# A change to a kernel

A Trainium2 kernel in raw Bass for eight cores. Each change is traced through the code before it is run; then its result is given, and at the end why.

## The inputs

From the reference program:

~~~python
kernel_name = 'mk_sandwich_d1_jaxref_1024_46088b'
def setup_inputs(seed: int = 0):
    np.random.seed(seed)
    _w = jnp.asarray
    def _L0_attn_setup():
        import jax, jax.numpy as jnp
        import numpy as np
        HIDDEN = 1024
        N_HEADS = 16
        HEAD_DIM = HIDDEN // N_HEADS
        WINDOW = 256
        HALF_W = WINDOW // 2
        GLOBAL_TOKENS = (0,)
        def _longformer_mask(seq_len: int) -> jnp.ndarray:
            idx = jnp.arange(seq_len)
            mask = jnp.abs(idx[:, None] - idx[None, :]) <= HALF_W
            for g in GLOBAL_TOKENS:
                if 0 <= g < seq_len:
                    mask = mask.at[g, :].set(True)
                    mask = mask.at[:, g].set(True)
            return mask
        key = jax.random.key(seed)
        ks = jax.random.split(key, 5)
        B, S = (1, 4096)
        scale = 0.02
        return {'x': jax.random.normal(ks[0], (B, S, HIDDEN), dtype=jnp.float32), 'Wq': jax.random.normal(ks[1], (HIDDEN, HIDDEN), dtype=jnp.float32) * scale, 'Wk': jax.random.normal(ks[2], (HIDDEN, HIDDEN), dtype=jnp.float32) * scale, 'Wv': jax.random.normal(ks[3], (HIDDEN, HIDDEN), dtype=jnp.float32) * scale, 'Wo': jax.random.normal(ks[4], (HIDDEN, HIDDEN), dtype=jnp.float32) * scale}
    _L0_attn_in = _L0_attn_setup()
    def _L0_ffn_setup():
        import jax, jax.numpy as jnp
        import numpy as np
        HIDDEN = 1024
        INNER = 4096
        def _weight_quant(w):
            scale = 1.0 / jnp.clip(jnp.mean(jnp.abs(w)), 1e-05)
            wq = jnp.clip(jnp.round(w * scale), -1.0, 1.0) / scale
            return w + jax.lax.stop_gradient(wq - w)
        def _act_quant(x):
            scale = 127.0 / jnp.clip(jnp.max(jnp.abs(x), axis=-1, keepdims=True), 1e-05)
            xq = jnp.clip(jnp.round(x * scale), -128.0, 127.0) / scale
            return x + jax.lax.stop_gradient(xq - x)
        def _bitlinear(x, w):
            return jnp.einsum('bsi,oi->bso', _act_quant(x), _weight_quant(w))
        key = jax.random.key(seed)
        k0, k1, k2, k3 = jax.random.split(key, 4)
        x = jax.random.normal(k0, (4, 2048, HIDDEN), dtype=jnp.float32)
        w_gate = jax.random.normal(k1, (INNER, HIDDEN), dtype=jnp.float32) / np.sqrt(HIDDEN)
        w_up = jax.random.normal(k2, (INNER, HIDDEN), dtype=jnp.float32) / np.sqrt(HIDDEN)
        w_down = jax.random.normal(k3, (HIDDEN, INNER), dtype=jnp.float32) / np.sqrt(INNER)
        return {'x': x, 'w_gate': w_gate, 'w_up': w_up, 'w_down': w_down}
    _L0_ffn_in = _L0_ffn_setup()
    _d = {
        "L0_attn_x": _L0_attn_in["x"],
        "L0_attn_Wq": _L0_attn_in["Wq"],
        "L0_attn_Wk": _L0_attn_in["Wk"],
        "L0_attn_Wv": _L0_attn_in["Wv"],
        "L0_attn_Wo": _L0_attn_in["Wo"],
        "L0_ffn_w_gate": _L0_ffn_in["w_gate"],
        "L0_ffn_w_up": _L0_ffn_in["w_up"],
        "L0_ffn_w_down": _L0_ffn_in["w_down"],
    }
    _x0 = _d["L0_attn_x"]
    _d["L0_attn_x"] = jax.random.normal(jax.random.fold_in(jax.random.key(seed), 1), (32, 2048, 1024), dtype=_x0.dtype)
    del _x0
    return _d
~~~

## The kernel

This version passes the check below. Parts that the changes do not touch are left out, as marked.

~~~python
import numpy as np
from contextlib import ExitStack
import concourse.bass as bass
import concourse.mybir as mybir
from concourse.bass_utils import run_bass_kernel_spmd
F32 = mybir.dt.float32
BF16 = mybir.dt.bfloat16
FP16 = mybir.dt.float16
FP8 = mybir.dt.float8e4
I32 = mybir.dt.int32
AF = mybir.ActivationFunctionType
ALU = mybir.AluOpType
AX = mybir.AxisListType
NCORES = 8
NSEQ = 4
S = 2048
NT = 16
NTILE = NSEQ * NT
H = 1024
HC = 8
NH = 16
INNER = 4096
IC = 32
ICB = 8
EPS = 1e-5
NW = 3
EXPOFF = -12.0
MAGIC = 1536.0
MAGIC23 = 12582912.0
FFN_DIMS = [(H, INNER), (H, INNER), (INNER, H)]
ATT = 5
FIRST = -5
LAST = NTILE + ATT + 1
VP = 132
VW = 8 * VP
def key_tiles(T):
    t = T % NT
    return [(c, T + c - 1) for c in range(3) if 0 <= t + c - 1 < NT]
def is_tile(i):
    return 0 <= i < NTILE
# ... lines 41 to 65 left out
class Plan:
# ... lines 67 to 73 left out
        for key in self.job_at:
# ... lines 75 to 79 left out
    def take(self, *key):
        self.fill[key] = self.n
        self.n += 1
    def unit(self, p, u):
        T = p - ATT
# ... lines 85 to 113 left out
def dma_slot(name, k, slots):
    return name + str((k - 1) % slots), 16 * ((k - 1) // slots + 1)
def k_col(i):
    return 512 * (i // 4 % 3) + 128 * (i % 4)
def q_col(i):
    return 512 * (i // 4 % 2) + 128 * (i % 4)
def bank(h, n):
    return h.work[n % NW]
def tensor_a(t_, h):
    sem, fill = h.sem, h.plan.fill
    seen = set()
    def take(n):
        if n >= NW:
            t_.wait_ge(sem["empty" + str(n % NW)], n // NW)
    def evicted(key):
        if key not in seen:
            seen.add(key)
            n = fill[key]
            t_.wait_ge(sem["empty" + str(n % NW)], n // NW + 1)
    def scores(T, u):
        U = 4 * T + u
# ... lines 135 to 142 left out
        order = [(2 * pr + e, c) for pr in range(2) for c in tiles for e in range(2)]
# ... lines 144 to 152 left out
    def values(T, u):
        U = 4 * T + u
# ... lines 155 to 157 left out
        for _, i in key_tiles(T):
# ... lines 159 to 165 left out
        A = h.A[U % 2]
# ... lines 167 to 180 left out
    def flip(key, src):
        n = fill[key]
        take(n)
        for j in range(4):
            mm = t_.matmul(bank(h, n)[:, 128 * j:128 * (j + 1)],
                           src[:, 128 * j:128 * (j + 1)], h.Ib[:], start=True, stop=True)
        mm.then_inc(sem["fill"], 1)
    def mini_scores(T):
        n = fill["q0s", T]
        t_.wait_ge(sem["q0bd"], T // NT + 1)
        take(n)
        for hc in range(HC):
            kc = 1536 * hc + k_col(T)
            mm = t_.matmul(bank(h, n)[:, 0:16], h.KT[:, kc:kc + 128],
                           h.Q0bd[:, 16 * hc:16 * (hc + 1)],
                           start=(hc == 0), stop=(hc == HC - 1))
        mm.then_inc(sem["fill"], 1)
    def mini_values(T):
        n = fill["q0a", T]
        evicted(("q0s", T))
        take(n)
        for hc in range(HC):
            o = VW * (T % 8) + VP * hc + 2
            t_.matmul(bank(h, n)[:, 2 * hc:2 * hc + 2], h.Vt[:, o:o + 128],
                      h.Aq0[:, 2 * hc:2 * hc + 2], start=True, stop=True)
        t_.matmul(bank(h, n)[:, 16:32], h.onesb[:], h.Aq0[:], start=True,
                  stop=True).then_inc(sem["fill"], 1)
    t_.wait_ge(sem["consts"], 1)
    for p in range(FIRST, LAST + 1):
        T = p - ATT
# ... lines 211 to 305 left out
def vector_a(v, h):
    sem, fill = h.sem, h.plan.fill
    step = 0
    def then(instr):
        nonlocal step
        step += 1
        instr.then_inc(sem["v_step"], 1)
        v.wait_ge(sem["v_step"], step)
    def filled(key):
        n = fill[key]
        v.wait_ge(sem["fill"], n + 1)
        return bank(h, n), sem["empty" + str(n % NW)]
    def stats_x(j):
        q = h.statsA[j % 2]
        ld, val = dma_slot("xld", j + 1, 3)
        v.wait_ge(sem[ld], val)
        v.bn_stats(q[:, 0:6], h.xt[j % 3][:, 0:512])
        then(v.bn_stats(q[:, 6:12], h.xt[j % 3][:, 512:1024]))
        v.bn_aggr(q[:, 12:14], q[:, 0:12]).then_inc(sem["var1"], 1)
    def norm_x(j):
        q = h.statsA[j % 2]
        v.wait_ge(sem["rstd1"], j + 1)
        if j >= 2:
            v.wait_ge(sem["fill"], fill["x", j - 2, 1] + 1)
        v.tensor_scalar(h.xh[j % 2][:], h.xt[j % 3][:], q[:, 12:13], q[:, 15:16],
                        ALU.subtract, ALU.mult).then_inc(sem["xhat"], 1)
    def stats_o(k, key, rows, pj, q):
        for g in range(2):
            n = fill["wo", key, g]
            v.wait_ge(sem["empty" + str(n % NW)], n // NW + 1)
        v.bn_stats(q[0:rows, 0:6], pj[0:rows, 0:512])
        then(v.bn_stats(q[0:rows, 6:12], pj[0:rows, 512:1024]))
        v.bn_aggr(q[0:rows, 12:14], q[0:rows, 0:12]).then_inc(sem["var2"], 1)
    def norm_o(k, rows, pj, q):
        v.wait_ge(sem["rstd2"], k + 1)
        v.tensor_scalar(pj[0:rows, :], pj[0:rows, :], q[0:rows, 12:13], q[0:rows, 15:16],
                        ALU.subtract, ALU.mult).then_inc(sem["y"], 1)
    def mask(T, u):
        U = 4 * T + u
# ... lines 345 to 355 left out
    def norm_av(T, u):
        U = 4 * T + u
        v.wait_ge(sem["valued"], U + 1)
        av = h.AV[:, 0:260].rearrange("p (a b) -> p a b", b=130)
        rc = h.rec[U % 2].rearrange("p (a e) -> p a e", e=2)
        then(v.reciprocal(rc, av[:, :, 0:130:129]))
        v.tensor_tensor(
            h.AO[:, 256 * u:256 * (u + 1)].rearrange("p (a e d) -> p a e d", e=2, d=64),
            av[:, :, 1:129].rearrange("p a (e d) -> p a e d", d=64),
            rc.unsqueeze(3).broadcast_to([128, 2, 2, 64]), ALU.mult,
        ).then_inc(sem["normed"], 1)
    def first_rows(s):
        for e in range(2):
            n = fill["qk", 4 * s, 15]
            v.wait_ge(sem["empty" + str(n % NW)], n // NW + 1)
            if s > 0:
                v.wait_ge(sem["fill"], fill["q0s", NT * s - 1] + 1)
            r = slice(64 * e, 64 * (e + 1))
            q0 = q_col(NT * s)
            cp = v.tensor_copy(h.Q0bd[r, e:e + 127:18], h.QT[r, q0:q0 + 7 * 1024 + 1:1024])
        cp.then_inc(sem["q0bd"], 1)
# ... lines 377 to 394 left out
        ps, empty = filled(("q0a", T))
# ... lines 396 to 410 left out
    for p in range(FIRST, LAST + 1):
        T = p - ATT
        for u in range(4):
# ... lines 414 to 430 left out
            if u >= 2 and is_tile(p + 4):
                j, g = p + 4, u - 2
                ps, empty = filled(("x", j, g))
                v.tensor_copy(
                    h.xhT[j // 4 % 2].rearrange("p (kc i c) -> p kc i c", i=4, c=128)[
                        :, 4 * g:4 * g + 4, j % 4, :],
                    ps.rearrange("p (j c) -> p j c", c=128)).then_inc(empty, 1)
            if u == 2 and is_tile(p + 5):
                norm_x(p + 5)
# ... lines 440 to 451 left out
            if u < 2 and is_tile(p):
                ps, empty = filled(("v", p, u))
                o = VW * (p % 8) + VP * 4 * u
                v.tensor_copy(
                    h.Vt[:, o:o + 4 * VP].rearrange("p (a b) -> p a b", b=VP)[:, :, 2:130],
                    ps.rearrange("p (a b) -> p a b", b=128)).then_inc(empty, 1)
            if u == 3 and p in h.plan.means:
                mi = h.plan.means[p]
# ... lines 460 to 468 left out
def scalar_a(s_, h):
    sem, fill = h.sem, h.plan.fill
    step = 0
    def rstd(q, rows, var, k, done):
        nonlocal step
        s_.wait_ge(sem[var], k + 1)
        step += 1
        s_.activation(q[0:rows, 14:15], q[0:rows, 13:14], AF.Ln,
                      bias=h.c_eps[0:rows, :]).then_inc(sem["s_step"], 1)
        s_.wait_ge(sem["s_step"], step)
        s_.activation(q[0:rows, 15:16], q[0:rows, 14:15], AF.Exp,
                      scale=-0.5).then_inc(sem[done], 1)
    def exps(T, u):
        U = 4 * T + u
        s_.wait_ge(sem["scored"], U + 1)
        a = h.A[U % 2].rearrange("p (e c) -> p e c", e=2)
        ps = h.S.rearrange("p (e c) -> p e c", e=2)[:, :, 0:768]
        if T % NT in (0, NT - 1):
            c = 128 if T % NT == 0 else 0
            a = a.rearrange("p e (h c) -> p e h c", h=2)[:, :, :, c:c + 256]
            ps = ps.rearrange("p e (h c) -> p e h c", h=2)[:, :, :, c:c + 256]
        s_.activation(a, ps, AF.Exp, bias=h.cm12[:]).then_inc(sem["exped"], 1)
    def evict_o(key, k, g, rows, pj):
        n = fill["wo", key, g]
        s_.wait_ge(sem["fill"], n + 1)
        if k >= 2:
            s_.wait_ge(sem["x1"], k - 1)
        s_.activation(pj[0:rows, 512 * g:512 * (g + 1)], bank(h, n)[0:rows, :], AF.Identity,
                      bias=h.czero[0:rows, :]).then_inc(sem["empty" + str(n % NW)], 1)
    s_.wait_ge(sem["consts"], 1)
    for p in range(FIRST, LAST + 1):
        T = p - ATT
        for u in range(4):
            if is_tile(T):
                exps(T, u)
            if u == 0 and is_tile(T) and T % NT >= 2:
                n = fill["s0", T]
                s_.wait_ge(sem["fill"], n + 1)
                s_.activation(h.A0[T % 2][:], bank(h, n)[:, 0:128], AF.Exp,
                              bias=h.cm12[:]).then_inc(sem["empty" + str(n % NW)], 1)
            if u == 2 and is_tile(T):
                n = fill["q0s", T]
                s_.wait_ge(sem["fill"], n + 1)
                s_.activation(h.Aq0[:], bank(h, n)[:, 0:16], AF.Exp,
                              bias=h.cm12[:]).then_inc(sem["empty" + str(n % NW)], 1)
            if u == 0 and is_tile(T - 2):
                rstd(h.statsB[T % 2], 128, "var2", T - 2, "rstd2")
            if u == 1 and is_tile(p + 5):
                rstd(h.statsA[(p + 5) % 2], 128, "var1", p + 5, "rstd1")
            if is_tile(p):
# ... lines 519 to 521 left out
                if c < 8:
                    o = 1536 * c + 512 * (m % 3)
                    s_.activation(h.KT[:, o:o + 512], bank(h, n)[:], AF.Identity,
                                  bias=h.czero[:]).then_inc(sem["empty" + str(n % NW)], 1)
                else:
                    o = 1024 * (c - 8) + 512 * (m % 2)
                    s_.activation(h.QT[:, o:o + 512], bank(h, n)[:], AF.Identity, scale=0.125,
                                  bias=h.czero[:]).then_inc(sem["empty" + str(n % NW)], 1)
            if (p, u) in h.plan.jobs:
                kind, mi, ti = h.plan.jobs[p, u]
# ... lines 532 to 534 left out
                if kind == "abs":
                    s_.wait_ge(sem[ld], val)
                    s_.activation(w[:], w[:], AF.Abs, accum_out=h.sabs[mi][:, ti:ti + 1]
                                  ).then_inc(sem["abs"], 1)
                else:
                    r = h.plan.terns[p, u]
                    s_.wait_ge(sem["rounded"], r + 1)
                    if r >= 2:
                        st, val = dma_slot("wtst", r - 1, 2)
                        s_.wait_ge(sem[st], val)
                    s_.activation(h.wt8[r % 2][:], w[:], AF.Sign, bias=h.cmagic[:],
                                  saturate=False).then_inc(sem["tern"], 1)
# ... lines 547 to 553 left out
def sync_a(q, h):
    sem, plan = h.sem, h.plan
    n_abs = n_tern = 0
    def load_x(j):
        if j >= 3:
            q.wait_ge(sem["xhat"], j - 2)
        ld, _ = dma_slot("xld", j + 1, 3)
        q.dma_start(out=h.xt[j % 3][:],
                    in_=h.xflat[128 * j:128 * (j + 1), :]).then_inc(sem[ld], 16)
    def load_w(k):
        kind, mi, ti = plan.jobs[plan.job_at[k]]
        rows, _ = FFN_DIMS[mi]
        r, cc = ti % (rows // 128), ti // (rows // 128)
        ld, _ = dma_slot("wld", k + 1, 3)
        q.dma_start(out=h.wld[k % 3][:],
                    in_=(h.wg, h.wu, h.wd)[mi][128 * r:128 * (r + 1),
                                               1024 * cc:1024 * (cc + 1)],
                    ).then_inc(sem[ld], 16)
    load_x(0)
    load_x(1)
    for p in range(FIRST, LAST + 1):
        T = p - ATT
# ... lines 576 to 620 left out
def gpsimd_a(g, h):
    sem, plan = h.sem, h.plan
    step = 0
    def done(instr):
        nonlocal step
        step += 1
        instr.then_inc(sem["g_step"], 1)
        g.wait_ge(sem["g_step"], step)
    for w, src, ld in ((h.wkT, h.wk, "wkld"), (h.wvT, h.wv, "wvld"), (h.wqT, h.wq, "wqld"),
                       (h.woT, h.wo, "wold")):
        for hf in range(2):
            g.dma_start(
                out=w.rearrange("p (kc o) -> p kc o", o=H)[:, :, 512 * hf:512 * (hf + 1)],
                in_=src[:, 512 * hf:512 * (hf + 1)].rearrange("(kc p) o -> p kc o", p=128),
            ).then_inc(sem[ld + str(hf)], 16)
    for buf, val in ((h.Ib, 1.0), (h.I16, 1.0)):
        done(g.memset(buf[:], val))
        done(g.affine_select(buf[:], buf[:], [[-1, 128]], ALU.is_equal, 0.0,
                             channel_multiplier=1))
    for buf, val in ((h.onesf32, 1.0), (h.onesb, 1.0), (h.b1536, MAGIC), (h.cm12, EXPOFF),
                     (h.cm1536, -MAGIC), (h.c_eps, EPS), (h.czero, 0.0), (h.cmagic, -MAGIC23),
                     (h.K0bd, 0.0), (h.Q0bd, 0.0), (h.Vt, 1.0), (h.row0, 0.0),
                     (h.mask, 1.0), (h.blocks, 1.0)):
        done(g.memset(buf[:], val))
# ... lines 645 to 656 left out
    for p in range(FIRST, LAST + 1):
        T = p - ATT
        for u in range(4):
            if (p, u) in plan.jobs and plan.jobs[p, u][0] == "tern":
# ... lines 661 to 663 left out
                g.wait_ge(sem["wscale"], mi + 1)
                g.wait_ge(sem[ld], val)
                w = h.wld[k % 3]
                g.tensor_scalar(w[:], w[:], h.wsb[mi][:], MAGIC23, ALU.mult,
                                ALU.add).then_inc(sem["rounded"], 1)
            if u == 1 and is_tile(T - 2):
                k = T - 2
                ld, val = dma_slot("xrld", k + 1, 2)
                g.wait_ge(sem[ld], val)
                g.wait_ge(sem["y"], k + 1)
                if k >= 2:
                    st, val = dma_slot("x1st", k - 1, 2)
                    g.wait_ge(sem[st], val)
                g.tensor_tensor(h.x1s[k % 2][:], h.xr[k % 2][:], h.pj[k % 2][:],
                                ALU.add).then_inc(sem["x1"], 1)
        if T == NTILE + 1:
            g.wait_ge(sem["xr0ld"], 16)
            g.wait_ge(sem["y"], NTILE + 1)
            g.tensor_tensor(h.x10[:], h.xr0[:], h.pj0[:], ALU.add).then_inc(sem["x1"], 1)
NBLK = NTILE * ICB
LAG_T = 9
LAG_D = 10
def flip_order():
    order = [("x", 0, 0), ("x", 0, 1)]
    for b in range(NBLK + LAG_T):
        t, icb = b // ICB, b % ICB
        if icb == 5 and t + 1 < NTILE:
            order += [("x", t + 1, 0), ("x", t + 1, 1)]
        if b >= LAG_T:
            order += [("h", b - LAG_T)]
    return {key: u for u, key in enumerate(order)}
def attention_done(e, h):
    sem, plan = h.sem, h.plan
    e.wait_ge(sem["fill"], plan.n)
    for b in range(NW):
        e.wait_ge(sem["empty" + str(b)], (plan.n - b + NW - 1) // NW)
    e.wait_ge(sem["normed"], 4 * NTILE)
    e.wait_ge(sem["x1"], NTILE + 1)
    for slot in range(2):
        e.wait_ge(sem["x1st" + str(slot)], 16 * (NTILE // 2 + (1 if slot == 0 else 0)))
    for slot in range(2):
        e.wait_ge(sem["wtst" + str(slot)], 16 * 48)
def tensor_b(t_, h):
    sem, ps = h.sem, h.psum
    use = flip_order()
    attention_done(t_, h)
    def flip(key, src):
        u = use[key]
        if u >= 2:
            t_.wait_ge(sem["flip_e"], u - 1)
        for j in range(4):
            mm = t_.matmul(ps["PB"][:, 512 * (u % 2) + 128 * j:512 * (u % 2) + 128 * (j + 1)],
                           src[:, 128 * j:128 * (j + 1)], h.I16[:], start=True, stop=True)
        mm.then_inc(sem["flip_f"], 1)
    def flip_x(t):
        for grp in range(2):
            t_.wait_ge(sem["uact"], 2 * t + grp + 1)
            flip(("x", t, grp), h.uact[t % 2][:, 512 * grp:512 * (grp + 1)])
    flip_x(0)
    for b in range(NBLK + LAG_D):
        t, icb = b // ICB, b % ICB
        if b < NBLK:
            if icb == 0:
                t_.wait_ge(sem["flip_e"], use["x", t, 1] + 1)
            if t == 0:
                t_.wait_ge(sem["wguld" + str(icb)], 32)
            if b >= 2:
                t_.wait_ge(sem["silu"], b - 1)
            for kc in range(HC):
                mm = t_.matmul(h.gate_ps[b % 2], h.xqT[t % 2][:, 128 * kc:128 * (kc + 1)],
                               h.wg_sb[:, INNER * kc + 512 * icb:INNER * kc + 512 * (icb + 1)],
                               start=(kc == 0), stop=(kc == HC - 1))
            mm.then_inc(sem["gate_f"], 1)
            if b >= 2:
                t_.wait_ge(sem["hprod"], b - 1)
            for kc in range(HC):
                mm = t_.matmul(h.up_ps[b % 2], h.xqT[t % 2][:, 128 * kc:128 * (kc + 1)],
                               h.wu_sb[:, INNER * kc + 512 * icb:INNER * kc + 512 * (icb + 1)],
                               start=(kc == 0), stop=(kc == HC - 1))
            mm.then_inc(sem["up_f"], 1)
            if icb == 5 and t + 1 < NTILE:
                flip_x(t + 1)
        if LAG_T <= b < NBLK + LAG_T:
            c = b - LAG_T
            ct, ck = c // ICB, c % ICB
            t_.wait_ge(sem["uh"], 4 * ct + ck // 2 + 1)
            flip(("h", c), h.uh[ct % 2][:, 512 * ck:512 * (ck + 1)])
        if b >= LAG_D:
            c = b - LAG_D
            ct, ck = c // ICB, c % ICB
            t_.wait_ge(sem["flip_e"], use["h", c] + 1)
            if ck == 0 and ct > 0:
                t_.wait_ge(sem["down_e"], ct)
            if ct == 0:
                t_.wait_ge(sem["wdld" + str(ck)], 16)
            for j in range(4):
                ic = 4 * ck + j
                for hf in range(2):
                    mm = t_.matmul(
                        ps["PA"][:, 512 * hf:512 * (hf + 1)],
                        h.hqT[c % 4][:, 128 * j:128 * (j + 1)],
                        h.wd_sb[:, H * ic + 512 * hf:H * ic + 512 * (hf + 1)],
                        start=(ic == 0), stop=(ic == IC - 1))
            if ck == ICB - 1:
                mm.then_inc(sem["down_f"], 1)
def vector_b(v, h):
    sem, ps = h.sem, h.psum
    attention_done(v, h)
    step = h.v_step_a
    def then(instr):
        nonlocal step
        step += 1
        instr.then_inc(sem["v_step"], 1)
        v.wait_ge(sem["v_step"], step)
    def rsqrt(q, a, y):
        v.tensor_scalar(q[:, y + 1:y + 2], q[:, a:a + 1], EPS, -0.5, ALU.add, ALU.mult)
        then(v.tensor_scalar(q[:, y + 2:y + 3], q[:, a:a + 1], EPS, None, ALU.add))
        then(v.tensor_scalar(q[:, y + 3:y + 4].bitcast(I32), q[:, y + 2:y + 3].bitcast(I32),
                             1, None, ALU.logical_shift_right))
        then(v.tensor_scalar(q[:, y:y + 1].bitcast(I32), q[:, y + 3:y + 4].bitcast(I32),
                             -1.0, 1597463007.0, ALU.mult, ALU.add))
        for it in range(3):
            then(v.tensor_scalar(q[:, y + 4:y + 5], q[:, y:y + 1], q[:, y:y + 1],
                                 q[:, y + 1:y + 2], ALU.mult, ALU.mult))
            then(v.tensor_scalar(q[:, y:y + 1], q[:, y + 4:y + 5], 1.5, q[:, y:y + 1],
                                 ALU.add, ALU.mult))
    def stats(t):
        q = h.statsC[t % 4]
        ld, val = dma_slot("x1ld", t + 1, 6)
        v.wait_ge(sem[ld], val)
        xs = h.x1t[t % 6]
        v.bn_stats(q[:, 32:38], xs[:, 0:512])
        v.bn_stats(q[:, 38:44], xs[:, 512:1024])
        v.reduce_max(q[:, 2:3], xs[:], AX.X)
        then(v.tensor_reduce(q[:, 3:4], xs[:], AX.X, ALU.min))
        then(v.bn_aggr(q[:, 0:2], q[:, 32:44]))
        v.tensor_tensor(q[:, 4:5], q[:, 2:3], q[:, 0:1], ALU.subtract)
        then(v.tensor_tensor(q[:, 5:6], q[:, 0:1], q[:, 3:4], ALU.subtract))
        then(v.tensor_tensor(q[:, 5:6], q[:, 4:5], q[:, 5:6], ALU.max))
    def quant(t):
# ... lines 804 to 813 left out
        then(v.tensor_scalar(q[:, 14:15], q[:, 14:15], MAGIC, None, ALU.add))
        for hf in range(2):
            c = slice(512 * hf, 512 * (hf + 1))
            v.tensor_scalar(h.uact[t % 2][:, c], h.x1t[t % 6][:, c], q[:, 13:14],
                            q[:, 14:15], ALU.mult, ALU.add).then_inc(sem["uact"], 1)
    def scales_h(t):
        q = h.statsC[t % 4]
        v.wait_ge(sem["hmax"], ICB * (t + 1))
        then(v.tensor_reduce(q[:, 21:22], h.hpart[t % 2][:], AX.X, ALU.max))
        then(v.tensor_scalar(q[:, 21:22], q[:, 21:22], 1e-5, None, ALU.max))
        then(v.reciprocal(q[:, 22:23], q[:, 21:22]))
        v.tensor_scalar(q[:, 20:21], q[:, 21:22], 1.0 / 127.0, h.dqb[2][:], ALU.mult,
                        ALU.mult)
        v.tensor_scalar(q[:, 19:20], q[:, 22:23], 127.0, None,
                        ALU.mult).then_inc(sem["hscale"], 1)
    def out_norm(t):
        q = h.statsC[t % 4]
        d = h.d_sb[t % 2]
        v.wait_ge(sem["down_e"], t + 1)
        v.bn_stats(q[:, 44:50], d[:, 0:512])
        then(v.bn_stats(q[:, 50:56], d[:, 512:1024]))
        then(v.bn_aggr(q[:, 24:26], q[:, 44:56]))
        rsqrt(q, 25, 26)
        if t >= 2:
            so, val = dma_slot("outst", t - 1, 2)
            v.wait_ge(sem[so], val)
        then(v.tensor_scalar(d[:], d[:], q[:, 24:25], q[:, 26:27], ALU.subtract, ALU.mult))
        v.tensor_tensor(h.out_sb[t % 2][:], h.x1t[t % 6][:], d[:],
                        ALU.add).then_inc(sem["out"], 1)
    stats(0)
    quant(0)
    for t in range(NTILE):
        q = h.statsC[t % 4]
        for icb in range(ICB):
            b = ICB * t + icb
            c = slice(512 * icb, 512 * (icb + 1))
            v.wait_ge(sem["silu"], b + 1)
            v.wait_ge(sem["up_f"], b + 1)
            if t >= 2 and icb == 0:
                v.wait_ge(sem["uh"], 4 * (t - 1))
            v.scalar_tensor_tensor(h.Hb[t % 2][:, c], h.gs_sb[b % 2][:], q[:, 18:19],
                                   h.up_ps[b % 2], ALU.mult,
                                   ALU.mult).then_inc(sem["hprod"], 1)
            v.wait_ge(sem["hprod"], b + 1)
            v.tensor_reduce(h.hpart[t % 2][:, icb:icb + 1], h.Hb[t % 2][:, c], AX.X,
                            ALU.max, apply_absolute_value=True).then_inc(sem["hmax"], 1)
            if icb == 1 and t + 1 < NTILE:
                stats(t + 1)
            if icb == 2 and t + 1 < NTILE:
                quant(t + 1)
            if icb == 4 and t >= 2:
                out_norm(t - 2)
        scales_h(t)
    out_norm(NTILE - 2)
    out_norm(NTILE - 1)
def scalar_b(s_, h):
    sem, ps = h.sem, h.psum
    use = flip_order()
    attention_done(s_, h)
    def evict_x(t):
        for grp in range(2):
            u = use["x", t, grp]
            s_.wait_ge(sem["flip_f"], u + 1)
            s_.activation(h.xqT[t % 2][:, 512 * grp:512 * (grp + 1)],
                          ps["PB"][:, 512 * (u % 2):512 * (u % 2) + 512], AF.Identity,
                          bias=h.cm1536[:]).then_inc(sem["flip_e"], 1)
    def round_h(t, part):
        if part == 0:
            s_.wait_ge(sem["hscale"], t + 1)
        c = slice(1024 * part, 1024 * (part + 1))
        s_.activation(h.uh[t % 2][:, c], h.Hb[t % 2][:, c], AF.Identity,
                      scale=h.statsC[t % 4][:, 19:20],
                      bias=h.b1536[:]).then_inc(sem["uh"], 1)
    evict_x(0)
    for b in range(NBLK + LAG_D + 1):
        t, icb = b // ICB, b % ICB
        if b > LAG_D and (b - LAG_D) % ICB == 0:
            dt = (b - LAG_D) // ICB - 1
            s_.wait_ge(sem["down_f"], dt + 1)
            if dt >= 2:
                s_.wait_ge(sem["out"], dt - 1)
            s_.activation(h.d_sb[dt % 2][:], ps["PA"][:], AF.Identity,
                          scale=h.statsC[dt % 4][:, 20:21],
                          bias=h.czero[:]).then_inc(sem["down_e"], 1)
        if b < NBLK:
            s_.wait_ge(sem["gate_f"], b + 1)
            if icb == 0:
                s_.wait_ge(sem["uact"], 2 * (t + 1))
            if b >= 2:
                s_.wait_ge(sem["hprod"], b - 1)
            s_.activation(h.gs_sb[b % 2][:], h.gate_ps[b % 2], AF.Silu,
                          scale=h.statsC[t % 4][:, 17:18],
                          bias=h.czero[:]).then_inc(sem["silu"], 1)
        if icb < 2 and 0 < t <= NTILE:
            round_h(t - 1, 2 * icb)
            round_h(t - 1, 2 * icb + 1)
        if icb == 5 and t + 1 < NTILE:
            evict_x(t + 1)
        if LAG_T <= b < NBLK + LAG_T:
            c = b - LAG_T
            u = use["h", c]
            s_.wait_ge(sem["flip_f"], u + 1)
            s_.activation(h.hqT[c % 4][:], ps["PB"][:, 512 * (u % 2):512 * (u % 2) + 512],
                          AF.Identity, bias=h.cm1536[:]).then_inc(sem["flip_e"], 1)
def sync_b(q, h):
    sem = h.sem
    attention_done(q, h)
    def load_x1(t):
        if t >= 6:
            q.wait_ge(sem["out"], t - 5)
        ld, _ = dma_slot("x1ld", t + 1, 6)
        q.dma_start(out=h.x1t[t % 6][:],
                    in_=h.x1d[128 * t:128 * (t + 1), :]).then_inc(sem[ld], 16)
    load_x1(0)
    for icb in range(ICB):
        for dst, src in ((h.wg_sb, h.wgTd), (h.wu_sb, h.wuTd)):
            q.dma_start(
                out=dst.rearrange("p (kc i) -> p kc i", i=INNER)[
                    :, :, 512 * icb:512 * (icb + 1)],
                in_=src[:, 512 * icb:512 * (icb + 1)].rearrange("(kc p) n -> p kc n", p=128),
            ).then_inc(sem["wguld" + str(icb)], 16)
        if icb == 0:
            load_x1(1)
    for ck in range(ICB):
        q.dma_start(
            out=h.wd_sb[:, 4 * H * ck:4 * H * (ck + 1)].rearrange("p (ic o) -> p ic o", o=H),
            in_=h.wdTd[512 * ck:512 * (ck + 1), :].rearrange("(ic p) o -> p ic o", p=128),
        ).then_inc(sem["wdld" + str(ck)], 16)
    for t in range(2, 5):
        load_x1(t)
    for to in range(NTILE):
        if to + 5 < NTILE:
            load_x1(to + 5)
        q.wait_ge(sem["out"], to + 1)
        so, _ = dma_slot("outst", to + 1, 2)
        q.dma_start(out=h.yflat[128 * to:128 * (to + 1), :],
                    in_=h.out_sb[to % 2][:]).then_inc(sem[so], 16)
    for slot in range(2):
        q.wait_ge(sem["outst" + str(slot)], 16 * NTILE // 2)
SEMS = (["consts", "g_step", "v_step", "s_step", "scored", "exped", "masked",
         "valued", "normed", "fill", "k0bd", "q0bd", "ao0", "var1", "rstd1", "xhat",
         "var2", "rstd2", "y", "x1", "xr0ld", "abs", "sabs", "wscale", "rounded", "tern",
         "flip_f", "flip_e", "gate_f", "silu", "up_f", "hprod", "hmax", "hscale", "uh",
         "uact", "down_f", "down_e", "out"]
        + [n + str(i) for n, k in (("empty", NW), ("wkld", 2), ("wvld", 2), ("wqld", 2),
                                   ("wold", 2), ("wld", 3), ("xld", 3), ("xrld", 2),
                                   ("x1st", 2), ("wtst", 2), ("x1ld", 6), ("wguld", 8),
                                   ("wdld", 8), ("outst", 2))
           for i in range(k)])
def build():
    nc = bass.Bass("TRN2", target_bir_lowering=False)
    h = Kern()
    h.plan = Plan()
    h.x = nc.dram_tensor("x", [NSEQ, S, H], F32, kind="ExternalInput").ap()
    h.xflat = h.x.rearrange("s t h -> (s t) h")
    h.wq = nc.dram_tensor("wq", [H, H], F32, kind="ExternalInput").ap()
    h.wk = nc.dram_tensor("wk", [H, H], F32, kind="ExternalInput").ap()
    h.wv = nc.dram_tensor("wv", [H, H], F32, kind="ExternalInput").ap()
    h.wo = nc.dram_tensor("wo", [H, H], F32, kind="ExternalInput").ap()
    h.wg = nc.dram_tensor("wg", [H, INNER], F32, kind="ExternalInput").ap()
    h.wu = nc.dram_tensor("wu", [H, INNER], F32, kind="ExternalInput").ap()
    h.wd = nc.dram_tensor("wd", [INNER, H], F32, kind="ExternalInput").ap()
    h.y = nc.dram_tensor("y", [NSEQ, S, H], F32, kind="ExternalOutput").ap()
    h.yflat = h.y.rearrange("s t h -> (s t) h")
    h.x1d = nc.dram_tensor("x1d", [NSEQ * S, H], BF16, kind="Internal").ap()
    h.wgTd = nc.dram_tensor("wgTd", [H, INNER], FP8, kind="Internal").ap()
    h.wuTd = nc.dram_tensor("wuTd", [H, INNER], FP8, kind="Internal").ap()
    h.wdTd = nc.dram_tensor("wdTd", [INNER, H], FP8, kind="Internal").ap()
    with ExitStack() as es:
        def sb(name, shape, dt):
            return es.enter_context(nc.sbuf_tensor(name, shape, dt))
        h.Ib = sb("Ib", [128, 128], BF16)
        h.I16 = sb("I16", [128, 128], FP16)
        h.onesf32 = sb("onesf32", [128, 128], F32)
        h.onesb = sb("onesb", [128, 128], BF16)
        h.b1536 = sb("b1536", [128, 1], F32)
        h.cm12 = sb("cm12", [128, 1], F32)
        h.cm1536 = sb("cm1536", [128, 1], F32)
        h.cmagic = sb("cmagic", [128, 1], F32)
        h.c_eps = sb("c_eps", [128, 1], F32)
        h.czero = sb("czero", [128, 1], F32)
        h.wsb = [sb(f"wsb{i}", [128, 1], F32) for i in range(3)]
        h.dqb = [sb(f"dqb{i}", [128, 1], F32) for i in range(3)]
        h.sem = {n: es.enter_context(nc.semaphore(n)) for n in SEMS}
        with ExitStack() as ea:
            def sa(name, shape, dt):
                return ea.enter_context(nc.sbuf_tensor(name, shape, dt))
            h.S = ea.enter_context(nc.psum_tensor("S", [128, 2048], F32))
            h.AV = ea.enter_context(nc.psum_tensor("AV", [128, 512], F32))
            h.work = [ea.enter_context(nc.psum_tensor(f"W{i}", [128, 512], F32))
# ... lines 1004 to 1041 left out
                def _(t):
                    tensor_a(t, h)
                @block.vector
                def _(v):
                    vector_a(v, h)
                @block.scalar
                def _(s_):
                    scalar_a(s_, h)
                @block.sync
                def _(q):
                    sync_a(q, h)
                @block.gpsimd
                def _(g):
                    gpsimd_a(g, h)
        with ExitStack() as eb:
            def sc(name, shape, dt):
                return eb.enter_context(nc.sbuf_tensor(name, shape, dt))
            h.psum = {}
            for p, w in (("PA", 1024), ("PB", 1024), ("PC", 512), ("PD", 512), ("PE", 512),
                         ("PF", 512)):
                h.psum[p] = eb.enter_context(nc.psum_tensor(p, [128, w], F32))
# ... lines 1063 to 1067 left out
            h.Hb = [sc(f"Hb{i}", [128, INNER], BF16) for i in range(2)]
            h.xqT = [sc(f"xqT{i}", [128, 1024], BF16) for i in range(2)]
            h.x1t = [sc(f"x1t{i}", [128, 1024], BF16) for i in range(6)]
            h.uact = [sc(f"uact{i}", [128, 1024], FP16) for i in range(2)]
            h.uh = [sc(f"uh{i}", [128, INNER], FP16) for i in range(2)]
            h.hqT = [sc(f"hqT{i}", [128, 512], BF16) for i in range(4)]
            h.gs_sb = [sc(f"gs_sb{i}", [128, 512], BF16) for i in range(2)]
            h.d_sb = [sc(f"d_sb{i}", [128, 1024], BF16) for i in range(2)]
            h.out_sb = [sc(f"out_sb{i}", [128, 1024], F32) for i in range(2)]
# ... lines 1077 to 1080 left out
                def _(t):
                    tensor_b(t, h)
                @block.vector
                def _(v):
                    vector_b(v, h)
                @block.scalar
                def _(s_):
                    scalar_b(s_, h)
                @block.sync
                def _(q):
                    sync_b(q, h)
    return nc
_PROGRAM_CACHE = {}
def _get_program():
    if "nc" not in _PROGRAM_CACHE:
        _PROGRAM_CACHE["nc"] = build()
    return _PROGRAM_CACHE["nc"]
# ... lines 1098 to 1118 left out
~~~

## The check

Each version is built for the chip and then run in the instruction-level simulator with its race detector on. The run must end, and the outputs must be finite and agree with the reference within bounds. A version can fail by a data race, a semaphore race, a deadlock, NaN or inf, wrong values, a read of memory that it has not written, or a refusal by the build. The simulator fills memory that was never written with NaN and refuses most reads of bytes that still belong to an earlier tile.

## Change 1, to the kernel above

~~~diff
--- before.py
+++ after.py
@@ -633,12 +633,12 @@
                 out=w.rearrange("p (kc o) -> p kc o", o=H)[:, :, 512 * hf:512 * (hf + 1)],
                 in_=src[:, 512 * hf:512 * (hf + 1)].rearrange("(kc p) o -> p kc o", p=128),
             ).then_inc(sem[ld + str(hf)], 16)
-    for buf, val in ((h.Ib, 1.0), (h.I16, 1.0)):
+    for buf, val in ((h.Ib, 1.0),):
         done(g.memset(buf[:], val))
         done(g.affine_select(buf[:], buf[:], [[-1, 128]], ALU.is_equal, 0.0,
                              channel_multiplier=1))
     for buf, val in ((h.onesf32, 1.0), (h.onesb, 1.0), (h.b1536, MAGIC), (h.cm12, EXPOFF),
-                     (h.cm1536, -MAGIC), (h.c_eps, EPS), (h.czero, 0.0), (h.cmagic, -MAGIC23),
+                     (h.c_eps, EPS), (h.czero, 0.0), (h.cmagic, -MAGIC23),
                      (h.K0bd, 0.0), (h.Q0bd, 0.0), (h.Vt, 1.0), (h.row0, 0.0),
                      (h.mask, 1.0), (h.blocks, 1.0)):
         done(g.memset(buf[:], val))
@@ -681,17 +681,7 @@
             g.wait_ge(sem["y"], NTILE + 1)
             g.tensor_tensor(h.x10[:], h.xr0[:], h.pj0[:], ALU.add).then_inc(sem["x1"], 1)
 NBLK = NTILE * ICB
-LAG_T = 9
 LAG_D = 10
-def flip_order():
-    order = [("x", 0, 0), ("x", 0, 1)]
-    for b in range(NBLK + LAG_T):
-        t, icb = b // ICB, b % ICB
-        if icb == 5 and t + 1 < NTILE:
-            order += [("x", t + 1, 0), ("x", t + 1, 1)]
-        if b >= LAG_T:
-            order += [("h", b - LAG_T)]
-    return {key: u for u, key in enumerate(order)}
 def attention_done(e, h):
     sem, plan = h.sem, h.plan
     e.wait_ge(sem["fill"], plan.n)
@@ -705,26 +695,13 @@
         e.wait_ge(sem["wtst" + str(slot)], 16 * 48)
 def tensor_b(t_, h):
     sem, ps = h.sem, h.psum
-    use = flip_order()
     attention_done(t_, h)
-    def flip(key, src):
-        u = use[key]
-        if u >= 2:
-            t_.wait_ge(sem["flip_e"], u - 1)
-        for j in range(4):
-            mm = t_.matmul(ps["PB"][:, 512 * (u % 2) + 128 * j:512 * (u % 2) + 128 * (j + 1)],
-                           src[:, 128 * j:128 * (j + 1)], h.I16[:], start=True, stop=True)
-        mm.then_inc(sem["flip_f"], 1)
-    def flip_x(t):
-        for grp in range(2):
-            t_.wait_ge(sem["uact"], 2 * t + grp + 1)
-            flip(("x", t, grp), h.uact[t % 2][:, 512 * grp:512 * (grp + 1)])
-    flip_x(0)
     for b in range(NBLK + LAG_D):
         t, icb = b // ICB, b % ICB
         if b < NBLK:
             if icb == 0:
-                t_.wait_ge(sem["flip_e"], use["x", t, 1] + 1)
+                fl, val = dma_slot("xqT", t + 1, 2)
+                t_.wait_ge(sem[fl], val)
             if t == 0:
                 t_.wait_ge(sem["wguld" + str(icb)], 32)
             if b >= 2:
@@ -741,17 +718,12 @@
                                h.wu_sb[:, INNER * kc + 512 * icb:INNER * kc + 512 * (icb + 1)],
                                start=(kc == 0), stop=(kc == HC - 1))
             mm.then_inc(sem["up_f"], 1)
-            if icb == 5 and t + 1 < NTILE:
-                flip_x(t + 1)
-        if LAG_T <= b < NBLK + LAG_T:
-            c = b - LAG_T
-            ct, ck = c // ICB, c % ICB
-            t_.wait_ge(sem["uh"], 4 * ct + ck // 2 + 1)
-            flip(("h", c), h.uh[ct % 2][:, 512 * ck:512 * (ck + 1)])
         if b >= LAG_D:
             c = b - LAG_D
             ct, ck = c // ICB, c % ICB
-            t_.wait_ge(sem["flip_e"], use["h", c] + 1)
+            if ck % 2 == 0:
+                fl, val = dma_slot("hqT", 4 * ct + ck // 2 + 1, 8)
+                t_.wait_ge(sem[fl], val)
             if ck == 0 and ct > 0:
                 t_.wait_ge(sem["down_e"], ct)
             if ct == 0:
@@ -761,7 +733,7 @@
                 for hf in range(2):
                     mm = t_.matmul(
                         ps["PA"][:, 512 * hf:512 * (hf + 1)],
-                        h.hqT[c % 4][:, 128 * j:128 * (j + 1)],
+                        h.hqT[ct % 2][:, 128 * ic:128 * (ic + 1)],
                         h.wd_sb[:, H * ic + 512 * hf:H * ic + 512 * (hf + 1)],
                         start=(ic == 0), stop=(ic == IC - 1))
             if ck == ICB - 1:
@@ -814,8 +786,21 @@
         then(v.tensor_scalar(q[:, 14:15], q[:, 14:15], MAGIC, None, ALU.add))
         for hf in range(2):
             c = slice(512 * hf, 512 * (hf + 1))
-            v.tensor_scalar(h.uact[t % 2][:, c], h.x1t[t % 6][:, c], q[:, 13:14],
-                            q[:, 14:15], ALU.mult, ALU.add).then_inc(sem["uact"], 1)
+            then(v.tensor_scalar(h.uact[:, c], h.x1t[t % 6][:, c], q[:, 13:14], q[:, 14:15],
+                                 ALU.mult, ALU.add))
+        if t >= 2:
+            fl, val = dma_slot("xqT", t - 1, 2)
+            v.wait_ge(sem[fl], val)
+        v.tensor_scalar(h.xq[t % 2][:], h.uact[:], -MAGIC, None,
+                        ALU.add).then_inc(sem["xq"], 1)
+    def whole_h(t, part):
+        c = slice(1024 * part, 1024 * (part + 1))
+        v.wait_ge(sem["uh"], 4 * t + part + 1)
+        if t >= 2:
+            fl, val = dma_slot("hqT", 4 * (t - 2) + part + 1, 8)
+            v.wait_ge(sem[fl], val)
+        v.tensor_scalar(h.hq[t % 2][:, c], h.uh[part % 2][:], -MAGIC, None,
+                        ALU.add).then_inc(sem["hq"], 1)
     def scales_h(t):
         q = h.statsC[t % 4]
         v.wait_ge(sem["hmax"], ICB * (t + 1))
@@ -857,6 +842,9 @@
             v.wait_ge(sem["hprod"], b + 1)
             v.tensor_reduce(h.hpart[t % 2][:, icb:icb + 1], h.Hb[t % 2][:, c], AX.X,
                             ALU.max, apply_absolute_value=True).then_inc(sem["hmax"], 1)
+            if icb < 2 and t > 0:
+                whole_h(t - 1, 2 * icb)
+                whole_h(t - 1, 2 * icb + 1)
             if icb == 1 and t + 1 < NTILE:
                 stats(t + 1)
             if icb == 2 and t + 1 < NTILE:
@@ -864,27 +852,22 @@
             if icb == 4 and t >= 2:
                 out_norm(t - 2)
         scales_h(t)
+    for part in range(4):
+        whole_h(NTILE - 1, part)
     out_norm(NTILE - 2)
     out_norm(NTILE - 1)
 def scalar_b(s_, h):
     sem, ps = h.sem, h.psum
-    use = flip_order()
     attention_done(s_, h)
-    def evict_x(t):
-        for grp in range(2):
-            u = use["x", t, grp]
-            s_.wait_ge(sem["flip_f"], u + 1)
-            s_.activation(h.xqT[t % 2][:, 512 * grp:512 * (grp + 1)],
-                          ps["PB"][:, 512 * (u % 2):512 * (u % 2) + 512], AF.Identity,
-                          bias=h.cm1536[:]).then_inc(sem["flip_e"], 1)
     def round_h(t, part):
         if part == 0:
             s_.wait_ge(sem["hscale"], t + 1)
         c = slice(1024 * part, 1024 * (part + 1))
-        s_.activation(h.uh[t % 2][:, c], h.Hb[t % 2][:, c], AF.Identity,
+        if 4 * t + part >= 2:
+            s_.wait_ge(sem["hq"], 4 * t + part - 1)
+        s_.activation(h.uh[part % 2][:], h.Hb[t % 2][:, c], AF.Identity,
                       scale=h.statsC[t % 4][:, 19:20],
                       bias=h.b1536[:]).then_inc(sem["uh"], 1)
-    evict_x(0)
     for b in range(NBLK + LAG_D + 1):
         t, icb = b // ICB, b % ICB
         if b > LAG_D and (b - LAG_D) % ICB == 0:
@@ -898,7 +881,7 @@
         if b < NBLK:
             s_.wait_ge(sem["gate_f"], b + 1)
             if icb == 0:
-                s_.wait_ge(sem["uact"], 2 * (t + 1))
+                s_.wait_ge(sem["xq"], t + 1)
             if b >= 2:
                 s_.wait_ge(sem["hprod"], b - 1)
             s_.activation(h.gs_sb[b % 2][:], h.gate_ps[b % 2], AF.Silu,
@@ -907,14 +890,6 @@
         if icb < 2 and 0 < t <= NTILE:
             round_h(t - 1, 2 * icb)
             round_h(t - 1, 2 * icb + 1)
-        if icb == 5 and t + 1 < NTILE:
-            evict_x(t + 1)
-        if LAG_T <= b < NBLK + LAG_T:
-            c = b - LAG_T
-            u = use["h", c]
-            s_.wait_ge(sem["flip_f"], u + 1)
-            s_.activation(h.hqT[c % 4][:], ps["PB"][:, 512 * (u % 2):512 * (u % 2) + 512],
-                          AF.Identity, bias=h.cm1536[:]).then_inc(sem["flip_e"], 1)
 def sync_b(q, h):
     sem = h.sem
     attention_done(q, h)
@@ -924,6 +899,21 @@
         ld, _ = dma_slot("x1ld", t + 1, 6)
         q.dma_start(out=h.x1t[t % 6][:],
                     in_=h.x1d[128 * t:128 * (t + 1), :]).then_inc(sem[ld], 16)
+    def flip_x(t):
+        q.wait_ge(sem["xq"], t + 1)
+        if t >= 2:
+            q.wait_ge(sem["up_f"], ICB * (t - 1))
+        fl, _ = dma_slot("xqT", t + 1, 2)
+        q.dma_start(out=h.xqT[t % 2].rearrange("p (kc t) -> p kc t", t=128),
+                    in_=h.xq[t % 2][:], transpose=True).then_inc(sem[fl], 16)
+    def flip_h(t, part):
+        q.wait_ge(sem["hq"], 4 * t + part + 1)
+        if t >= 2:
+            q.wait_ge(sem["down_f"], t - 1)
+        fl, _ = dma_slot("hqT", 4 * t + part + 1, 8)
+        c = slice(1024 * part, 1024 * (part + 1))
+        q.dma_start(out=h.hqT[t % 2][:, c].rearrange("p (kc t) -> p kc t", t=128),
+                    in_=h.hq[t % 2][:, c], transpose=True).then_inc(sem[fl], 16)
     load_x1(0)
     for icb in range(ICB):
         for dst, src in ((h.wg_sb, h.wgTd), (h.wu_sb, h.wuTd)):
@@ -934,6 +924,7 @@
             ).then_inc(sem["wguld" + str(icb)], 16)
         if icb == 0:
             load_x1(1)
+            flip_x(0)
     for ck in range(ICB):
         q.dma_start(
             out=h.wd_sb[:, 4 * H * ck:4 * H * (ck + 1)].rearrange("p (ic o) -> p ic o", o=H),
@@ -941,24 +932,32 @@
         ).then_inc(sem["wdld" + str(ck)], 16)
     for t in range(2, 5):
         load_x1(t)
-    for to in range(NTILE):
-        if to + 5 < NTILE:
-            load_x1(to + 5)
-        q.wait_ge(sem["out"], to + 1)
-        so, _ = dma_slot("outst", to + 1, 2)
-        q.dma_start(out=h.yflat[128 * to:128 * (to + 1), :],
-                    in_=h.out_sb[to % 2][:]).then_inc(sem[so], 16)
+    for t in range(NTILE + 2):
+        if 0 < t <= NTILE:
+            for part in range(4):
+                flip_h(t - 1, part)
+        if t + 1 < NTILE:
+            flip_x(t + 1)
+        if t >= 2:
+            to = t - 2
+            q.wait_ge(sem["out"], to + 1)
+            so, _ = dma_slot("outst", to + 1, 2)
+            q.dma_start(out=h.yflat[128 * to:128 * (to + 1), :],
+                        in_=h.out_sb[to % 2][:]).then_inc(sem[so], 16)
+            if to + 5 < NTILE:
+                load_x1(to + 5)
     for slot in range(2):
         q.wait_ge(sem["outst" + str(slot)], 16 * NTILE // 2)
 SEMS = (["consts", "g_step", "v_step", "s_step", "scored", "exped", "masked",
          "valued", "normed", "fill", "k0bd", "q0bd", "ao0", "var1", "rstd1", "xhat",
          "var2", "rstd2", "y", "x1", "xr0ld", "abs", "sabs", "wscale", "rounded", "tern",
-         "flip_f", "flip_e", "gate_f", "silu", "up_f", "hprod", "hmax", "hscale", "uh",
-         "uact", "down_f", "down_e", "out"]
+         "gate_f", "silu", "up_f", "hprod", "hmax", "hscale", "uh",
+         "xq", "hq", "down_f", "down_e", "out"]
         + [n + str(i) for n, k in (("empty", NW), ("wkld", 2), ("wvld", 2), ("wqld", 2),
                                    ("wold", 2), ("wld", 3), ("xld", 3), ("xrld", 2),
                                    ("x1st", 2), ("wtst", 2), ("x1ld", 6), ("wguld", 8),
-                                   ("wdld", 8), ("outst", 2))
+                                   ("wdld", 8), ("outst", 2),
+                                   ("xqT", 2), ("hqT", 8))
            for i in range(k)])
 def build():
     nc = bass.Bass("TRN2", target_bir_lowering=False)
@@ -983,12 +982,10 @@
         def sb(name, shape, dt):
             return es.enter_context(nc.sbuf_tensor(name, shape, dt))
         h.Ib = sb("Ib", [128, 128], BF16)
-        h.I16 = sb("I16", [128, 128], FP16)
         h.onesf32 = sb("onesf32", [128, 128], F32)
         h.onesb = sb("onesb", [128, 128], BF16)
         h.b1536 = sb("b1536", [128, 1], F32)
         h.cm12 = sb("cm12", [128, 1], F32)
-        h.cm1536 = sb("cm1536", [128, 1], F32)
         h.cmagic = sb("cmagic", [128, 1], F32)
         h.c_eps = sb("c_eps", [128, 1], F32)
         h.czero = sb("czero", [128, 1], F32)
@@ -1068,9 +1065,11 @@
             h.Hb = [sc(f"Hb{i}", [128, INNER], BF16) for i in range(2)]
             h.xqT = [sc(f"xqT{i}", [128, 1024], BF16) for i in range(2)]
             h.x1t = [sc(f"x1t{i}", [128, 1024], BF16) for i in range(6)]
-            h.uact = [sc(f"uact{i}", [128, 1024], FP16) for i in range(2)]
-            h.uh = [sc(f"uh{i}", [128, INNER], FP16) for i in range(2)]
-            h.hqT = [sc(f"hqT{i}", [128, 512], BF16) for i in range(4)]
+            h.uact = sc("uact", [128, 1024], FP16)
+            h.xq = [sc(f"xq{i}", [128, 1024], BF16) for i in range(2)]
+            h.uh = [sc(f"uh{i}", [128, 1024], FP16) for i in range(2)]
+            h.hq = [sc(f"hq{i}", [128, INNER], BF16) for i in range(2)]
+            h.hqT = [sc(f"hqT{i}", [128, INNER], BF16) for i in range(2)]
             h.gs_sb = [sc(f"gs_sb{i}", [128, 512], BF16) for i in range(2)]
             h.d_sb = [sc(f"d_sb{i}", [128, 1024], BF16) for i in range(2)]
             h.out_sb = [sc(f"out_sb{i}", [128, 1024], F32) for i in range(2)]
~~~

### Trace

1. The diff, hunk by hunk.
 - gpsimd_a: drops the fills of `I16` and `cm1536`.
 - Before tensor_b: drops `LAG_T` and `flip_order`.
 - tensor_b: drops PE flips through `PB`; waits on `xqT*` and `hqT*`; reads `hqT[ct % 2][:, 128 * ic:...]`.
 - vector_b: one `uact`, new `xq[t % 2]`, new `whole_h` writing `hq[t % 2]`, semaphores `xq` and `hq`; `whole_h` calls at icb 0 and 1 and after the loop.
 - scalar_b: drops evictions; `round_h` writes `uh[part % 2]` behind `hq`; Silu waits on `xq`.
 - sync_b: `flip_x`, `flip_h` as transposing DMAs; a new loop of `NTILE + 2` trips.
 - SEMS: drops `flip_f`, `flip_e`, `uact`; adds `xq`, `hq`, 2 `xqT`, 8 `hqT`.
 - build: drops two constants; new shapes for `uact`, `xq`, `uh`, `hq`, `hqT`.

2. Are dropped names still read? The printed readers of `I16`, `cm1536`, `flip_e`, `flip_f`, `use` and `LAG_T` were all in removed blocks. `flip` in tensor_a uses `Ib`. Parts of quant, gpsimd_a and build are left out and cannot be checked. `PB` stays allocated and idle.

3. Space. Old `uact` 4 KiB, `uh` 16, `hqT` 4 make 24 KiB; new `uact` 2, `xq` 4, `uh` 4, `hq` 16, `hqT` 16 make 42. Printed neighbours are `Hb` 16, `xqT` 4, `x1t` 12, `gs_sb` 2, `d_sb` 4, `out_sb` 8, or 46. The weights arrive from FP8 DRAM tensors by an SP queue that cannot cast, so they take 3 × 32 = 96. The sum is 184 KiB plus small items, against about 208 usable. Their declarations are left out, but far more than 5 KiB remains.

4. Is the transpose legal and laid out right? The Trainium skill's DMA page allows the plain transpose only from SP or ACT, into SBUF, on 2-byte types, with partitions a multiple of 16. Here `q` is SP, both sides are BF16 in SBUF, there are 128 partitions and slices start at multiples of 2048 bytes within a tensor. `flip_x` turns [128 tokens, 1024] into `p (kc t) -> p kc t`; the matmul takes `128 * kc` with features on partitions, which agrees if the 3-D output means feature `128*kc + p`. For h, part 2 writes columns 2048..3071, ic 16..23; ck = 4 reads ic 16..19 and ck = 5 reads 20..23, so `ck // 2` names the right part. How the builder reads the 3-D output is not printed.

5. Could two transpose streams corrupt each other? That page warns about different streams in flight together. Both flips use SP, and no GpSimd or ACT transposes appear in the second phase. One stream remains.

6. `xq` and `xqT`. quant(0) writes both `uact` halves, each with `then`, so the read that forms `xq[0]` is behind a semaphore. It increments `xq` to 1; `flip_x(0)` waits 1 and posts `xqT0` = 16; the PE at t = 0 waits `dma_slot("xqT", 1, 2)`, `xqT0` ≥ 16. For t = 2, vector waits `dma_slot("xqT", 1, 2)`, the end of flip 0, before rewriting `xq[0]`. `flip_x(2)` waits `up_f` ≥ 8, all blocks of tile 0, before rewriting `xqT[0]`. At t = 63 the PE waits `xqT1` ≥ 512, the 32nd fill. Is `uact` overwritten early by quant(t+1)? Vector has passed a `silu` wait of tile t, and Silu there waits `xq` ≥ t + 1. Ordered.

7. `uh`. Number k = 4t + part goes to slot part % 2; scalar waits `hq` ≥ k − 1, meaning number k − 2 was read. k = 2 needs `hq` ≥ 1, k = 255 needs 254. Vector waits `uh` ≥ k + 1 first. Both directions close. Values: fp16 near 1536 has step 1, and −1536 yields integers within ±128, exact in BF16.

8. `hq` and `hqT`. For t = 2, part 0, vector waits `dma_slot("hqT", 1, 8)` = `hqT0` ≥ 16, flip (0,0) landed. `flip_h(2, 0)` waits `hq` ≥ 9 and `down_f` ≥ 1, so tile 0's down matmuls have read `hqT[0]`. Fill 9 raises `hqT0` to 32, and the PE waits `dma_slot("hqT", 9, 8)`, 32. Can a later DMA's early counts meet an earlier wait? The next DMA on a slot needs `down_f` after the PE's wait and `hq` after vector's wait. One flight per semaphore, so no.

9. Does vector meet scalar in a cycle? At b = 8t vector does hprod(8t), then `whole_h(t-1, 0)` and part 1, needing `uh`; scalar posts silu(8t), then rounds parts 0 and 1. Part 0 needs `hscale` ≥ t, from the end of vector's tile t−1; part 1 needs only hq of the previous tile. At b = 8t+1 scalar posts silu, then part 2 waits for `whole_h(t-1, 0)`, which vector does one block earlier. No cycle.

10. The PE against SP. Trip t does `flip_h(t-1)`, `flip_x(t+1)`, then `out` ≥ t − 1. Middle trip t = 10: hq 37..40 come in vector tile 10, icb 0 and 1; `down_f` ≥ 8 comes at PE b = 73, before; xq 12 at icb 2; `up_f` ≥ 80, tile 9 done; `out` ≥ 9 from out_norm(8) at icb 4. That needs `down_e` 9, scalar b = 82, after `down_f` 9 at PE b = 81, which uses `flip_h(8)` of trip 9. The PE at b = 82 needs `flip_h(9, 0)`, made from vector block 80, whose gate and up are already issued. Progress holds.

11. Startup and loads. SP stops at `flip_x(0)` after weight block 0, but quant(0) needs only `load_x1(0)`. Trip 2 issues `load_x1(5)`; stats(5) runs in tile 4. `load_x1(6)` waits `out` ≥ 1, satisfied.

12. The end. Scalar rounds tile 63 at b = 512 and 513; vector's four trailing `whole_h` calls answer it; trip 64 flips 253..256. out_norm(62) needs `down_e` 63 from scalar b = 514; the last down eviction is b = 522, inside `range(523)`. Trip 65 stores tile 63. Both `outst` slots reach 512.

13. Removed waits. `flip_e` guarded `xqT`, `hqT` and `PB`; the first two have DMA waits and `PB` has no user. `Hb[t % 2]` keeps `uh` ≥ 4(t−1). `gs_sb`, `d_sb`, `PA` and the gate/up banks keep theirs. `statsC` column 17 is covered by `xq`, incremented later on vector.

14. Forecast: a pass. The riskiest new access is the transposing DMA into `hqT`, closed by `q.wait_ge(sem["down_f"], t - 1)` with the per-slot `hqT` waits. The remaining doubt is the builder's reading of the 3-D transposed output and left-out uses of removed names.

Verdict before the run: it passes the check (chance of passing: 80 in 100).

### Result

The version passed the check. It also gave the right result on a Trainium2 chip.

## Why change 1 passed

A near version failed with a semaphore race:

~~~text
SemaphoreRace: SP (I-50531) increments semaphore 190:hqT3 from 1008 to 1024 and is not ordered after PE (I-37754)'s wait for it >= 1008, which can be met by SP (I-50517) (incremented it to 1008) and also by this update: on hardware the wait may pass after either.
~~~

From that version to this one:

~~~diff
--- before.py
+++ after.py
@@ -723,5 +723,5 @@
             ct, ck = c // ICB, c % ICB
             if ck % 2 == 0:
-                fl, val = dma_slot("hqT", 4 * ct + ck // 2 + 1, 4)
+                fl, val = dma_slot("hqT", 4 * ct + ck // 2 + 1, 8)
                 t_.wait_ge(sem[fl], val)
             if ck == 0 and ct > 0:
@@ -798,5 +798,5 @@
         v.wait_ge(sem["uh"], 4 * t + part + 1)
         if t >= 2:
-            fl, val = dma_slot("hqT", 4 * (t - 2) + part + 1, 4)
+            fl, val = dma_slot("hqT", 4 * (t - 2) + part + 1, 8)
             v.wait_ge(sem[fl], val)
         v.tensor_scalar(h.hq[t % 2][:, c], h.uh[part % 2][:], -MAGIC, None,
@@ -911,5 +911,5 @@
         if t >= 2:
             q.wait_ge(sem["down_f"], t - 1)
-        fl, _ = dma_slot("hqT", 4 * t + part + 1, 4)
+        fl, _ = dma_slot("hqT", 4 * t + part + 1, 8)
         c = slice(1024 * part, 1024 * (part + 1))
         q.dma_start(out=h.hqT[t % 2][:, c].rearrange("p (kc t) -> p kc t", t=128),
@@ -958,5 +958,5 @@
                                    ("x1st", 2), ("wtst", 2), ("x1ld", 6), ("wguld", 8),
                                    ("wdld", 8), ("outst", 2),
-                                   ("xqT", 2), ("hqT", 4))
+                                   ("xqT", 2), ("hqT", 8))
            for i in range(k)])
 def build():
~~~

The easiest place to break is the completion count of the transposing DMAs into `hqT`. `flip_h(t, part)` waits only for `hq` and for `down_f` ≥ t − 1, and that `down_f` count does not place it after the PE's wait for tile t − 1.

With 4 slots, part 3 of every tile increments `hqT3`. The PE waits for 16·63 = 1008 for tile 62; `flip_h(63, 3)` raises it to 1024, as the message prints. That DMA waits for `down_f` ≥ 62, which covers the tiles up to 61 only.

Earlier tiles were ordered by another path: `whole_h(t + 1, 3)` runs after block 8(t + 2) + 1, whose `up_f` the PE issues after its part 3 wait at b = 8t + 16. Tile 63's trailing `whole_h` calls need only `up_f` up to block 511, while the wait for tile 62's part 3 stands at b = 512. Parts 0 to 2 are waited for at 506, 508 and 510, so of the PE's waits only the one on `hqT3` is left unordered.

With 8 slots the slot's next user is tile t + 2, which waits for `down_f` ≥ t + 1, posted after all the PE's waits for tile t. Vector's wait in `whole_h(t + 2, part)` precedes the `hq` count that releases that DMA. The message states the rule; the Trainium skill's DMA page also warns against two DMAs in flight on one semaphore.

The trace in hindsight. The forecast was right. Step 8 decided it, with "The next DMA on a slot needs `down_f` after the PE's wait and `hq` after vector's wait": tile t + 2 does wait for `down_f` ≥ t + 1. It did not show that 4 slots would fail, nor look at the tail, where the near version raced.



Steps 2, 3 and 13 rested partly on left-out lines: unseen readers of removed names, the weights' declarations and part of quant. Step 4 left open how the 3-D transposed output is laid out. The pass, and the right result on the chip, settle that layout and the fear of an unseen reader. The 4-slot version on a chip is not run.

To carry over. When DMA fills share a rotating set of semaphores, check that each fill's issue is ordered, for every wait on that semaphore's previous fill, after the wait or after the completions it counts, and check the final trips separately, since ordering lent by later loop work ends there.
